# A change to a kernel

A Trainium2 kernel in raw Bass. Each change is traced through the code before it is run; then its result is given, and at the end why.

## The inputs

From the reference program:

~~~python
kernel_name = 'mk_gnn_ffn_d1_gnn_r16_6a6ccc'
~~~

The reference program's inputs, by name, type and shape:

~~~text
x: float32 [3125, 768]
src: int32 [50000]
dst: int32 [50000]
L0_gnn_W0: float32 [768, 768]
L0_gnn_al0: float32 [12, 64]
L0_gnn_ar0: float32 [12, 64]
L0_gnn_b0: float32 [768]
L0_gnn_W1: float32 [768, 768]
L0_gnn_al1: float32 [12, 64]
L0_gnn_ar1: float32 [12, 64]
L0_gnn_b1: float32 [768]
L0_gnn_W2: float32 [768, 768]
L0_gnn_al2: float32 [1, 768]
L0_gnn_ar2: float32 [1, 768]
L0_gnn_b2: float32 [768]
L0_ffn_Wr: float32 [8, 768]
L0_ffn_Wi: float32 [8, 192, 768]
L0_ffn_bi: float32 [8, 192]
L0_ffn_Wo: float32 [8, 768, 192]
L0_ffn_bo: float32 [8, 768]
~~~

## The kernel

This version passes the check below. Parts that the changes do not touch are left out, as marked.

~~~python
from contextlib import ExitStack
import concourse.bass as bass
from concourse import mybir
F32 = mybir.dt.float32
F32R = mybir.dt.float32r
BF16 = mybir.dt.bfloat16
I32 = mybir.dt.int32
U32 = mybir.dt.uint32
U8 = mybir.dt.uint8
ALU = mybir.AluOpType
ACT = mybir.ActivationFunctionType
AX_X = mybir.AxisListType.X
P = 128
N, D = 3125, 768
NE = 50000
NB = -(-N // P)
# ... lines 17 to 19 left out
ET = -(-NE // P)
HEADS = (12, 12, 1)
HMAX = max(HEADS)
G = 5
# ... lines 24 to 29 stand in the diff
NG = V // G
NI = -(-NG // NBUF)
LAST_GROUPS = NG - (NI - 1) * NBUF
ROW = D + HMAX
# ... lines 34 to 38 left out
EX, FF = 8, 192
# ... lines 40 to 51 left out
class Chain:
    def __init__(self, eng, sem):
        self.eng, self.sem, self.base, self.turns = eng, sem, 0, 0
    def link(self, instruction):
        self.mark(instruction)
        self.follow()
    def mark(self, instruction):
        instruction.then_inc(self.sem, 1)
        self.base += 1
    def follow(self):
        self.eng.wait_ge(self.sem, self.base + self.turns)
    def enter(self, turn, per):
        self.start, self.per, self.turns = self.base, per, turn * per
# ... lines 65 to 77 left out
def gnn_ffn(nc, x, edges, gnn, ffn, out):
    with ExitStack() as ctx:
        def sb(name, shape, dt=F32):
            return ctx.enter_context(nc.sbuf_tensor(name, shape, dt))
        def sem(name):
            return ctx.enter_context(nc.semaphore(name))
# ... lines 84 to 86 left out
        local = nc.dram_tensor("local", (V, P), U8, kind="Internal").ap()
        mixed = [nc.dram_tensor(f"mixed{l}", (NPAD, D), F32, kind="Internal").ap() for l in range(3)]
        PS = ctx.enter_context(nc.psum_tensor("PS", [P, 8, 512], F32))
        with nc.sbuf_tensor("arena_h", [P, 2 * IN_ARENA * G * SLOT], BF16) as arena_h:
            pass
        arena = sb("arena", [P, IN_ARENA * G * SLOT])
        with nc.sbuf_tensor("W_rest_r", [P, 3, KC, D + 2 * HMAX], F32R) as W_rest_r:
            pass
        W = sb("W", [P, 3, KC, D + 2 * HMAX])
        with nc.sbuf_tensor("parts", [P, RING, 2, ROW], F32R) as parts:
            with nc.sbuf_tensor("S_weighted", [P, NBUF, G, P], F32) as S_weighted:
                pass
        with nc.sbuf_tensor("iota_i", [P, V], I32) as iota_i:
            pass
        with nc.sbuf_tensor("xT_rest", [P, 2, D], F32R) as xT_rest:
            with nc.sbuf_tensor("local_rows", [P, 4 * P], BF16) as local_rows:
                below = EX * 2 * 2 * HALF - KC * (D + 2 * HMAX) - 2 * D - 2 * P
                with nc.sbuf_tensor("below_W", [P, below], F32) as below_W:
                    with nc.sbuf_tensor("W_lead", [P, KC, D + 2 * HMAX], F32R) as W_lead:
# ... lines 106 to 116 left out
        token_i = sb("token_i", [P, NB], I32)
        token_of = sb("token_of", [P, NS], I32)
        target_of = sb("target_of", [P, NS], I32)
        gate_of = sb("gate_of", [P, NS])
        place_of = sb("place_of", [P, TOP, NB], I32)
        expert_at = sb("expert_at", [1, NS // 2, 4], I32)
# ... lines 123 to 126 left out
        iota_row = sb("iota_row", [P, P])
        eps = sb("eps", [P, 2])
        src_k = sb("src_k", [P, V], I32)
# ... lines 130 to 136 stand in the diff
        ert = sb("ert", [P, NB, HMAX])
        erp = sb("erp", [P, NB * 3 * 2 * HMAX], BF16)
        gm = sb("gm", [P, HMAX])
        gmb = sb("gmb", [P, 2, HMAX])
        with nc.sbuf_tensor("place_first", [P, TOP, EARLY, P], BF16) as place_first:
            pass
        S = sb("S", [P, NBUF, G, P], F32R)
        with nc.sbuf_tensor("local_b", [P, NBUF, G * P], U8) as local_b:
            with nc.sbuf_tensor("ST_b", [P, NBUF, G * P], BF16) as ST_b:
                pass
        ST = sb("ST", [P, NBUF, G, P])
        with nc.sbuf_tensor("place_last", [P, TOP, NB - EARLY, P], BF16) as place_last:
            pass
        apart = sb("apart", [P, G, P])
        wt = sb("wt", [P, NBUF, G, HMAX])
        wu = sb("wu", [P, G, 2 * HMAX])
# ... lines 153 to 155 left out
        local_codes = sb("local_codes", [P, 4 * P], U8)
        sums = sb("sums", [P, D])
# ... lines 158 to 167 left out
        s_rows_k = sem("s_rows_k"); s_rows_f = sem("s_rows_f"); s_turned = sem("s_turned"); s_tables = sem("s_tables")
# ... lines 169 to 180 left out
        s_gmT = sem("s_gmT"); s_diag = sem("s_diag"); s_gmB = sem("s_gmB"); s_erm = sem("s_erm")
        s_leading = sem("s_leading"); s_rest = sem("s_rest"); s_ones = sem("s_ones")
        s_tick = sem("s_tick")
# ... lines 184 to 190 stand in the diff
        s_lg = sem("s_lg"); s_kept = [sem(f"s_kept{j}") for j in range(LN_OUT)]
        s_kept_x2 = [sem(f"s_kept_x2{j}") for j in range(LN_IN)]
        s_d = sem("s_d"); s_e = sem("s_e"); s_pairs = sem("s_pairs"); s_ranks = sem("s_ranks")
# ... lines 194 to 199 left out
        s_dve = sem("s_dve"); s_acts = sem("s_acts"); s_pool = sem("s_pool"); s_den = sem("s_den"); s_tick_act = sem("s_tick_act"); s_tick_dve = sem("s_tick_dve")
        flat_PS = PS[:, :, :].rearrange("p b n -> p (b n)")
        AHEAD = U
        def sweep_nodes(eng, stages, chain=None, per=0, count=NB, rolled=True, start=0):
            def steps(i, ts):
# ... lines 205 to 208 left out
            if not rolled:
                steps(None, range(-max(lead for _, lead in stages), count - min(lead for _, lead in stages)))
                return
            steps(None, range(start - max(lead for _, lead in stages), 2))
            trips = (count - 4) // 2
            with eng.Fori(1, 1 + trips) as i:
                if chain:
                    chain.enter(i - 1, per)
                steps(i, (0, 1))
            if chain:
                chain.leave(trips)
            steps(None, range(2 + 2 * trips, count - min(lead for _, lead in stages)))
        def free_again(eng, b, sem, l):
            if b.reuse:
                eng.wait_ge(sem, b.n + (NB * l - 1))
# ... lines 224 to 230 stand in the diff
            return PS[:, b:b + 2, :].rearrange("p b n -> p (b n)")
        def sum_width(l):
            return D + max(HEADS[l], 2)
# ... lines 234 to 246 left out
        def edge_heads(l, jj, n=1):
            return group_rows(l, jj)[:, :, D:D + n * HEADS[l]]
        def group_bank(jj):
# ... lines 250 to 255 stand in the diff
            return group_bank(jj)[:, 2 * P:2 * P + G * HEADS[l]].rearrange("p (g h) -> p g h", g=G)
        def split_before(l):
            left_out = [sum(at >= LAST_GROUPS * G for at in x) for x in SPLIT[:l]]
            return NI * sum(len(x) for x in SPLIT[:l]) - sum(left_out)
        def uses(jj):
            return NI if jj < LAST_GROUPS else NI - 1
# ... lines 262 to 265 left out
        def bk_f():
            return prep(V, V)
        def entered():
            return prep(2 * V, V)[0:NB - 1]
        def rows_f():
            return prep(3 * V, 4 * 2 * P)
        def tile_ends():
            return gate[:, 48:56].bitcast(I32)
# ... lines 274 to 279 left out
        def held_sums(b):
            return flat_W[:, bass.ds((b % HELD) * D + W_REST, D)]
# ... lines 282 to 292 left out
        def ln_banks(b):
            return flat_banks(2 * ((b + 1) % 2))
# ... lines 295 to 348 left out
        def _(sp):
# ... lines 350 to 370 left out
            def copy_x(b):
                sp.dma_start(out[bass.ds(b.row0(), b.rows), :], x[bass.ds(b.row0(), b.rows), :]).then_inc(s_base, 16)
            for l in range(3):
                if l:
                    sp.wait_ge(s_agg, V * l + AHEAD - 2 * G)
# ... lines 376 to 391 left out
                for g in range(0, NG, 2):
                    groups = min(2, NG - g)
# ... lines 394 to 413 left out
            sp.wait_ge(s_agg, V * 3 + AHEAD - 2 * G)
            for b in range(early):
                load_sums(b)
            sp.wait_ge(s_agg, V * 3 + AHEAD - G)
# ... lines 418 to 434 left out
        def _(pool):
# ... lines 436 to 455 left out
            pool.sem_inc(s_tick)
            for c in range(4):
                n = min(P, V - c * P)
                nc.gpsimd.indirect_dma_start(ek[0:n, c * 2 * P:(c + 1) * 2 * P], None, edges[:, :],
                                             bass.IndirectOffsetOnAxis(tki[0:n, c:c + 1], 0)).then_inc(s_rows_k, 16)
            def store(l):
                def run(b):
# ... lines 463 to 465 left out
                    pool.sem_inc(s_tick)
                    nc.gpsimd.dma_start(table[l][bass.ds(b.row0(), P), 0:table_width(l)],
                                        zr(b.q, table_width(l))).then_inc(s_stored[b.q], 16)
                    if l == 1:
                        nc.gpsimd.dma_start(out[bass.ds(b.row0(), P), :], last_bias[:, :], accum_op=ALU.add).then_inc(s_bias_added, 16)
                    if l == 2:
                        nc.gpsimd.dma_start(out[bass.ds(b.row0(), P), :], zr(b.q, D), accum_op=ALU.add).then_inc(s_x_kept[b.q], 16)
                return run
            def keep_rows(b):
                pool.wait_ge(s_turnable, b + 1)
                pool.sem_inc(s_tick)
# ... lines 477 to 482 left out
            def add_to_tokens(n):
# ... lines 484 to 492 left out
                pool.sem_inc(s_tick)
                nc.gpsimd.indirect_dma_start(out[:, :], bass.IndirectOffsetOnAxis(
                    target_of[:, n:n + 1].bitcast(U32), 0), zr(n % 2, D), None, compute_op=ALU.add).then_inc(s_added[n % 2], 16)
            for l in range(3):
# ... lines 497 to 508 left out
                pool.sem_inc(s_tick)
                for k in range(V):
                    pool.wait_ge(s_agg, V * l + k + 1)
# ... lines 512 to 514 left out
                    nc.gpsimd.indirect_dma_start(
                        edge_row(l, k % U)[:, 0:table_width(l)], None, table[l][:, :],
                        bass.IndirectOffsetOnAxis(src_k[:, k:k + 1].bitcast(U32), 0)).then_inc(s_z[k % U], 16)
# ... lines 518 to 530 left out
        def _(act):
# ... lines 532 to 544 left out
            def make_xT(l, banks):
                def xt(b):
                    act.wait_ge(s_xTp, b.n + (NB * l + 1))
                    free_again(act, b, s_zp, l)
                    nc.scalar.activation(xT_lead(b.q), banks(b.q)[:, 0:D], ACT.Copy).then_inc(s_xT, 1)
# ... lines 550 to 563 left out
            def lead_of_W(l, ks):
                if l:
                    act.wait_ge(s_waug, KC + l)
                for k in ks:
                    if l == 0:
                        act.wait_ge(s_waug, k + 1)
                    nc.scalar.activation(W_lead[:, k, 0:z_width(l)], W[:, l, k, 0:z_width(l)], ACT.Copy).then_inc(s_W_lead, 1)
            def node_sweep(l):
                xt = make_xT(l, lambda q: turned_banks(l, q))
                finish_rows = make_finish(l)
                def copy_z(b):
# ... lines 575 to 580 left out
                    nc.scalar.activation(zr(b.q, z_width(l)), flat_banks(4 + 2 * b.q)[:, 0:z_width(l)],
                                         ACT.Copy).then_inc(s_zr, 1)
# ... lines 583 to 589 left out
            def edge_sweep(l):
                H = HEADS[l]
                def leading(g, i, jj):
                    for j in range(G):
# ... lines 594 to 598 left out
                        if H > 1:
                            act.wait_ge(s_msg, g * G + (V * l + j + 1))
                        else:
                            act.wait_ge(s_exp, g + (NG * l + 1))
                        act.wait_ge(s_agg, U * i + (V * l + at + 1))
                        if H > 1:
                            nc.scalar.activation(parts[:, n, 0, 0:D + H], row[:, 0:D + H], ACT.Copy).then_inc(s_leading, 1)
                        else:
                            weight = row[:, D:D + 1]
                            nc.scalar.activation(parts[:, n, 0, D:D + 2], weight.broadcast_to([P, 2]), ACT.Copy)
                            nc.scalar.activation(parts[:, n, 0, 0:D], row[:, 0:D], ACT.Copy,
                                                 scale=weight).then_inc(s_leading, 1)
                def close_blocks(g):
                    lo, hi = nc.values_load_multi_w_load_instructions(
                        b_g[0:1, bass.ds(g, 1), 0:2].rearrange("o g j -> o (g j)"),
                        engines=[mybir.EngineType.Activation], min_val=0, max_val=NB,
                        skip_runtime_bounds_check_because="b(k) is a sum of NB - 1 comparisons")[1]
                    with act.If(lo < hi):
                        with act.Fori(lo, hi) as b:
# ... lines 618 to 624 stand in the diff
                    act.sem_inc(s_tick_act)
                    nc.scalar.activation(den[:, :, :].rearrange("p b h -> p (b h)")[:, bass.ds(b * H, H)],
                                         at[:, 1, total - H:total], ACT.Copy).then_inc(s_den, 1)
                    act.wait_ge(s_sums_st, b * 16 + 16 * (NB * l + 1))
                    act.sem_inc(s_tick_act)
                    home = held_sums(b) if l == 2 else sums[:, :]
                    nc.scalar.activation(home.rearrange("p (c n) -> p c n", c=2), at[:, :, 0:HALF], ACT.Copy).then_inc(s_sums, 1)
                    act.wait_ge(s_sums, b + (NB * l + 1))
# ... lines 633 to 639 stand in the diff
                    if H > 1:
                        nc.scalar.activation(weights_of(l, jj), wt[:, jj, :, 0:H], ACT.Exp)
                    nc.scalar.activation(edge_heads(l, jj), wt[:, jj, :, 0:H], ACT.Exp).then_inc(s_exp, 1)
                def one_hots(g, jj):
                    act.wait_ge(s_agg, G * g + (V * l + AHEAD - (NBUF - 1) * G))
                    if l or not isinstance(g, int) or g:
                        act.wait_ge(s_S, g + NG * l)
                    for j in range(G):
                        o = nc.scalar.activation(apart[:, j, :], iota_row[:, :], ACT.Abs, scale=-1.0,
                                                 bias=dst_k[:, bass.ds(g * G + j, 1)])
                    o.then_inc(s_apart, 1)
                    act.wait_ge(s_apart, g + (NG * sum(h > 1 for h in HEADS[:l]) + 1))
                    nc.scalar.activation(S[:, jj, :, :], apart[:, :, :], ACT.Relu, scale=-1.0,
                                         bias=ones[:, 0:1]).then_inc(s_S, 1)
                def body(i, last, first=False):
                    groups = LAST_GROUPS if last else NBUF
                    for jj in range(groups):
                        g = NBUF * i + jj
                        leading(g, i, jj)
                        if not (last and jj == groups - 1):
                            weights(g + 1, (jj + 1) % NBUF)
                        if jj or not first:
                            close_blocks(g - 1)
                        if H > 1 and (not last or jj + 2 < groups):
                            one_hots(g + 2, (jj + 2) % NBUF)
# ... lines 665 to 669 left out
                body(0, False, first=True)
                with act.Fori(1, NI - 1) as i:
                    body(i, False)
                body(NI - 1, True)
                if l < 2:
                    make_finish(l + 1)(Block(0))
                close_blocks(NG - 1)
                if l < 2:
                    act.wait_ge(s_agg, V * (l + 1) + AHEAD)
# ... lines 679 to 695 left out
            def turned_rows(b):
# ... lines 697 to 699 left out
                nc.scalar.activation(ln_xT(b), ln_banks(b)[:, 0:D], ACT.Copy).then_inc(s_xT, 1)
            def logits_rows(b):
# ... lines 702 to 704 left out
                nc.scalar.activation(logits_turned(b), ln_banks(b)[0:EX, 7 * P:8 * P], ACT.Copy).then_inc(s_lgT_rows, 1)
# ... lines 706 to 717 left out
            for j in range(TOP):
                act.wait_ge(s_slotted, j + 1)
                nc.scalar.activation(numbers()[:, 1, j], at_slot()[:, j], ACT.Copy,
# ... lines 721 to 724 left out
            def copy_xT(b):
                act.wait_ge(s_xgTp, b.n + 1)
                if b.reuse:
                    act.wait_ge(s_up, b.n - 1)
                nc.scalar.activation(token_xT(b.q), flat_banks(0)[:, 0:D], ACT.Copy).then_inc(s_xgT, 1)
            sweep_nodes(act, [(gelu, 0), (copy_xT, 1)], count=NS)
# ... lines 731 to 737 stand in the diff
            pe.wait_ge(s_prep, 1)
            nc.tensor.matmul(PS[:, 0, 0:NB - 1], ones[:, :], tiles_below(), start=True, stop=True)
            nc.tensor.matmul(PS[0:NB - 1, 1, 4:5], tiles_below(), ones[:, 0:1], start=True, stop=True).then_inc(s_cnt, 1)
            pe.wait_ge(s_prep, 2)
            nc.tensor.matmul(PS[:, 4, 0:V], ones[0:NB - 1, :], entered(), start=True, stop=True)
            for c in range(4):
                n = min(P, V - c * P)
                last = nc.tensor.matmul(PS[0:n, 1, c:c + 1], entered()[:, c * P:c * P + n], ones[0:NB - 1, 0:1],
                                        start=True, stop=True)
            last.then_inc(s_tk, 1)
            pe.wait_ge(s_rows_f, 1)
            for j in range(2):
                for c in range(4):
                    n = min(P, V - c * P)
                    last = nc.tensor.transpose(PS[:, 2 + j, c * P:c * P + n],
                                               rows_f()[0:n, (2 * c + j) * P:(2 * c + j + 1) * P], ident[0:n, 0:n])
            last.then_inc(s_turned, 1)
            def turn_rows(l, banks):
                def turn(b):
# ... lines 757 to 763 stand in the diff
                    o.then_inc(s_xTp, 1)
                return turn
            def node_sweep(l):
# ... lines 767 to 789 left out
                H = HEADS[l]
# ... lines 791 to 793 left out
                pe.wait_ge(s_diag, l + 1)
                nc.tensor.matmul(PS[:, 7, P:P + H], ones[0:H, :], gmb[0:H, 0, 0:H], start=True, stop=True).then_inc(s_gmB, 1)
            def edge_sweep(l):
# ... lines 797 to 819 stand in the diff
                        pe.wait_ge(s_rest, len(SPLIT[l]) * i + (n + 1 + split_before(l)))
                        onehot = S[:, jj, j, :]
                        rows = [parts[:, n, part, :] for part in range(2)]
                    else:
# ... lines 824 to 858 stand in the diff
            def turn(b):
                pe.wait_ge(s_turnable, b + 1)
                if b >= 2:
# ... lines 862 to 866 left out
            def logits(b):
# ... lines 868 to 875 left out
            def ranks(b0, b1, part):
                pe.wait_ge(s_pairs, part)
# ... lines 878 to 881 left out
            for b in range(NB + 4):
                if 2 <= b <= NB + 1:
                    logits(b - 2)
# ... lines 885 to 891 stand in the diff
                    turn(b)
                if b == NB - 3:
                    ranks(0, EARLY, 1)
# ... lines 895 to 915 left out
            def turn_tokens(b):
# ... lines 917 to 919 left out
                for k in range(KC):
                    o = nc.tensor.transpose(flat_banks(0)[:, k * P:(k + 1) * P], token_rows(b.n)[:, k * P:(k + 1) * P],
                                            ident[:, :])
                o.then_inc(s_xgTp, 1)
            def up(b):
                if b.q == 0:
                    experts[:] = nc.values_load_multi_w_load_instructions(
                        expert_at[0:1, bass.ds(b.turn, 1), 0:3].rearrange("o s j -> o (s j)"),
                        engines=[mybir.EngineType.PE], min_val=0, max_val=EX - 1,
# ... lines 929 to 934 left out
                for k in range(KC):
                    o = nc.tensor.matmul(to, token_xT(b.q)[:, k * P:(k + 1) * P], WiT[:, k, bass.ds(e * FF, FF)],
                                         start=(k == 0), stop=(k == KC - 1))
                o.then_inc(s_up, 1)
            def down(b):
# ... lines 940 to 942 left out
                flat = WoT[:, :, :, :, :].rearrange("p e c j d -> p (e c j d)")
                for c in range(2):
                    for j, rows in ((0, FH), (1, FH + 1)):
                        o = nc.tensor.matmul(PS[:, 4 + 2 * b.q + c, 0:HALF], hT(b.q)[0:rows, j * P:(j + 1) * P],
                                             flat[0:rows, bass.ds(e * (2 * D) + (2 * c + j) * HALF, HALF)],
# ... lines 948 to 964 left out
        def _(dve):
            dc = Chain(dve, s_dve)
            link = dc.link
            dve.wait_ge(s_const, 12)
            def augment(l, k, j):
                H = HEADS[l]
                link(nc.vector.tensor_tensor(product, W[:, l, k, 0:D], vectors(l, j), ALU.mult))
                link(nc.vector.tensor_reduce(W[:, l, k, D + j * H:D + (j + 1) * H],
                                             product.rearrange("p (h d) -> p h d", h=H), AX_X, ALU.add))
            product = x2(0)
            def augment_first(ks):
                for k in ks:
                    for j in range(2):
                        augment(0, k, j)
                    dve.sem_inc(s_waug, 1)
            tail = V - 3 * P
            enter, enter_at, visit = gate[:, 8:8 + NB - 1], gate[0:NB - 1, 80:81], gate[:, 84:88]
# ... lines 982 to 984 left out
            link(nc.vector.tensor_scalar(enter, iota_f()[:, 0:NB - 1], float(P), float(P), ALU.mult, ALU.add))
            link(nc.vector.tensor_scalar(visit, iota_row[:, 0:4], float(P), own[:, 0:1], ALU.mult, ALU.add))
            link(nc.vector.tensor_scalar(late, visit[0:tail, 3:4], float(VISITS), 1000.0 * P, ALU.is_ge, ALU.mult))
# ... lines 988 to 990 left out
            below = rows_f()[:, 0:(NB - 1) * 4].rearrange("p (b c) -> p b c", c=4)
            link(nc.vector.tensor_tensor(below, ends_f.unsqueeze(1).broadcast_to([P, NB - 1, 4]),
                                         enter.unsqueeze(2).broadcast_to([P, NB - 1, 4]), ALU.is_lt))
            nc.vector.tensor_reduce(tiles_below(), below, AX_X, ALU.add).then_inc(s_prep, 1)
# ... lines 995 to 998 left out
            link(nc.vector.scalar_tensor_tensor(out=enter, in0=iota_f()[:, 0:NB - 1], scalar=1.0, in1=PS[:, 0, 0:NB - 1],
# ... lines 1000 to 1005 left out
            link(nc.vector.tensor_tensor(tile[:, 0:3], visit[:, 0:3], PS[:, 1, 0:3], ALU.subtract))
            link(nc.vector.tensor_tensor(tile[0:tail, 3:4], visit[0:tail, 3:4], PS[0:tail, 1, 3:4], ALU.subtract))
            nc.vector.tensor_scalar(gate[:, 0:3].bitcast(U32), tile[:, 0:3], float(ET - 1), None, ALU.min).then_inc(s_tki, 1)
            nc.vector.tensor_scalar(gate[0:tail, 3:4].bitcast(U32), tile[0:tail, 3:4], float(ET - 1), None, ALU.min).then_inc(s_tki, 1)
            link(nc.vector.tensor_scalar(base[:, 0:3], PS[:, 1, 0:3], float(P), None, ALU.mult))
            link(nc.vector.scalar_tensor_tensor(out=base[0:tail, 3:4], in0=PS[0:tail, 1, 3:4], scalar=float(P), in1=late,
                                                op0=ALU.mult, op1=ALU.add))
            link(nc.vector.tensor_copy(bk_f(), PS[:, 4, 0:V]))
            link(nc.vector.tensor_copy(b_k[0:1, 0:V], bk_f()[0:1, :]))
            link(nc.vector.memset(b_k[0:1, V:V + 1], NB))
            starts = b_k[0:1, 0:V].rearrange("o (g j) -> o g j", j=G)
# ... lines 1017 to 1024 stand in the diff
            dve.wait_ge(s_rows_k, 16 * 4)
            three = 3 * 2 * P
            link(nc.vector.tensor_copy(rows_f()[:, 0:three], rows_f()[:, 0:three].bitcast(I32)))
            link(nc.vector.tensor_copy(rows_f()[0:tail, three:], rows_f()[0:tail, three:].bitcast(I32)))
            dve.sem_inc(s_rows_f, 1)
            augment_first((5,))
            for c in range(4):
                n = min(P, V - c * P)
                link(nc.vector.tensor_scalar(local_rows[0:n, c * P:(c + 1) * P], rows_f()[0:n, (2 * c + 1) * P:(2 * c + 2) * P],
                                             base[0:n, c:c + 1], -1.0, ALU.subtract, ALU.max))
# ... lines 1035 to 1037 left out
            def tables():
                dve.wait_ge(s_turned, 1)
                link(nc.vector.tensor_copy(src_k[:, :], PS[:, 2, 0:V]))
                link(nc.vector.scalar_tensor_tensor(out=dst_k[:, :], in0=bk_f(), scalar=-float(P), in1=PS[:, 3, 0:V],
                                                    op0=ALU.mult, op1=ALU.add))
                if V > VISITS:
                    link(nc.vector.memset(dst_k[:, VISITS:V], NO_NODE))
                dve.sem_inc(s_tables, 1)
            W_parts = [(l, k, j) for l in (1, 2) for k in range(KC) for j in range(2)]
            def augment_next(b):
# ... lines 1048 to 1051 left out
                if W_parts:
                    l, k, j = W_parts.pop(0)
                    augment(l, k, j)
                    if (k, j) == (KC - 1, 1):
                        dve.sem_inc(s_waug, 1)
# ... lines 1057 to 1060 left out
            def moments(b, rows):
# ... lines 1062 to 1064 left out
                dve.sem_inc(s_tick_dve)
                nc.vector.bn_aggr(st[:, 12:14], st[:, 0:12]).then_inc(s_stat, 1)
            def normalise(b, rows, k):
# ... lines 1068 to 1070 left out
                link(nc.vector.tensor_scalar(xr(b.q), rows, st[:, 12:13], st[:, 15:16], ALU.subtract, ALU.mult))
            def den_flat(l):
                return den[:, :, :].rearrange("p b h -> p (b h)")[:, 0:NB * HEADS[l]]
            def denominators(l, first=0, last=NB):
                some = den_flat(l)[:, first * HEADS[l]:last * HEADS[l]]
                dve.wait_ge(s_den, NB * l + last)
                link(nc.vector.tensor_scalar(some, some, 1.0e-37, None, ALU.max))
                link(nc.vector.reciprocal(some, some))
            def divided(b, u, l):
                H = HEADS[l]
                u = u.rearrange("p (h d) -> p h d", h=H)
                return nc.vector.tensor_tensor(
                    u, u, den_flat(l)[:, bass.ds(b.n * H, H)].unsqueeze(2).broadcast_to([P, H, D // H]), ALU.mult)
            def rest_of_W(l, ks, done):
                for n, k in enumerate(ks):
                    dve.wait_ge(s_W_lead, KC * l + done + n + 1)
                    nc.vector.tensor_tensor(W_low(l, k), W[:, l, k, 0:z_width(l)], f32(W_lead[:, k, 0:z_width(l)]),
                                            ALU.subtract).then_inc(s_W_rest, 1)
            def node_sweep(l):
                H = HEADS[l]
# ... lines 1091 to 1100 left out
                def finish(b):
# ... lines 1102 to 1109 left out
                    dve.sem_inc(s_rows, 1)
                    dve.sem_inc(s_in_used, 1)
                def end(b):
                    dve.wait_ge(s_zr, b.n + (NB * l + 1))
                    el, er = zr(b.q, D + H)[:, D:D + H], zr(b.q, D + 2 * H)[:, D + H:D + 2 * H]
                    nc.vector.tensor_copy(ert_flat(l)[:, bass.ds(b.n * H, H)], er)
                    link(nc.vector.tensor_tensor(gm[0:b.rows, 0:H], gm[0:b.rows, 0:H], el[0:b.rows], ALU.max))
                    if H > 1:
                        link(nc.vector.tensor_scalar(er, el, SLOPE, None, ALU.mult))
                    dve.sem_inc(s_tab, 1)
                def rest_of_rows(b):
                    dve.wait_ge(s_xT, b.n + (NB * l + 1))
                    nc.vector.tensor_tensor(xT_rest[:, b.q, :], turned_banks(l, b.q)[:, 0:D], f32(xT_lead(b.q)),
                                            ALU.subtract).then_inc(s_xT_rest, 1)
# ... lines 1124 to 1126 left out
                else:
# ... lines 1128 to 1132 left out
                    dve.wait_ge(s_agg, V * l + AHEAD - G)
# ... lines 1134 to 1144 left out
                else:
                    stages = [(finish, 1), (end, -1), (begin, 2), (rest_of_rows, 1)]
                    sweep_nodes(dve, stages, dc, 2 * (4 + (2 if H > 1 else 1)), start=2)
                dve.wait_ge(s_gmT, l + 1)
                link(nc.vector.tensor_reduce(gmb[0:H, 1, 0:1], PS[0:H, 7, 0:P], AX_X, ALU.max))
                nc.vector.tensor_scalar(gmb[0:H, 0, 0:H], ident[0:H, 0:H], gmb[0:H, 1, 0:1], None,
                                        ALU.mult).then_inc(s_diag, 1)
# ... lines 1152 to 1156 left out
                if H > 1:
                    link(nc.vector.tensor_reduce(shift[:, :], PS[:, 7, P:P + H], AX_X, ALU.max))
                    link(nc.vector.tensor_scalar(shift[:, :], shift[:, :], 0.0, None, ALU.max))
                    link(nc.vector.tensor_tensor(first, ert3, highest, ALU.add))
                    link(nc.vector.scalar_tensor_tensor(out=first, in0=first, scalar=SLOPE, in1=first, op0=ALU.mult, op1=ALU.max))
                    link(nc.vector.tensor_scalar(first, first, -1.0, shift[:, 0:1], ALU.mult, ALU.add))
                    link(nc.vector.scalar_tensor_tensor(out=second, in0=ert3, scalar=SLOPE, in1=first, op0=ALU.mult, op1=ALU.add))
                    link(nc.vector.tensor_tensor(first, ert3, first, ALU.add))
                else:
                    link(nc.vector.tensor_copy(first, ert3))
                    link(nc.vector.tensor_tensor(ert3, ert3, highest, ALU.add))
                    link(nc.vector.scalar_tensor_tensor(out=second, in0=ert3, scalar=SLOPE, in1=ert3, op0=ALU.mult, op1=ALU.max))
                part = [erp[:, 0:NB * 6 * H].rearrange("p (b j h) -> p b j h", b=NB, j=3)[:, :, j, :] for j in range(3)]
                link(nc.vector.tensor_copy(part[0], e3))
                link(nc.vector.tensor_tensor(e3, e3, part[0], ALU.subtract))
                link(nc.vector.tensor_copy(part[1], e3))
                nc.vector.tensor_tensor(part[2], e3, part[1], ALU.subtract).then_inc(s_erm, 1)
            def edge_sweep(l):
                H = HEADS[l]
                def turned(g, i, jj):
                    dve.wait_ge(s_lb[jj // 2], 16 * i + 16 * (uses(jj - jj % 2) * l + 1))
                    nc.vector.tensor_scalar(ST_b[:, jj, :], local_b[:, jj, :], own_code[:, 0:1], None,
                                            ALU.is_equal).then_inc(s_ST, 1)
# ... lines 1180 to 1196 stand in the diff
                    def both_logits():
                        dve.wait_ge(s_er, g + (NG * l + 1))
                        for j in range(jj * G, (jj + 1) * G):
                            dve.wait_ge(s_z[j], 16 * i + 16 * (uses(jj) * l + 1))
                        dc.mark(nc.vector.scalar_tensor_tensor(out=wu[:, :, 0:2 * H], in0=edge_heads(l, jj, 2), scalar=shift[:, 0:1],
                                                               in1=er, op0=ALU.subtract, op1=ALU.add))
                    def higher():
                        dc.follow()
# ... lines 1205 to 1211 stand in the diff
                    if H > 1:
                        z = row[:, 0:D].rearrange("p (h d) -> p h d", h=H)
                        a = weights_of(l, jj)[:, j, :].unsqueeze(2).broadcast_to([P, H, D // H])
                        nc.vector.tensor_tensor(z, z, a, ALU.mult).then_inc(s_msg, 1)
                    elif at in SPLIT[l]:
                        nc.vector.tensor_scalar(S[:, jj, j, :], columns(jj), dst_k[:, bass.ds(g * G + j, 1)], None,
                                                ALU.is_equal).then_inc(s_msg, 1)
                        rest(g, i, jj, j)
                    else:
                        nc.vector.tensor_scalar(S_weighted[:, jj, j, :], columns(jj), dst_k[:, bass.ds(g * G + j, 1)],
                                                row[:, D:D + 1], ALU.is_equal, ALU.mult).then_inc(s_msg, 1)
                def rest(g, i, jj, j):
# ... lines 1224 to 1227 left out
                    high, low = (parts[:, n, part, :] for part in range(2))
                    if H > 1:
                        nc.vector.tensor_tensor(low[:, 0:D + H], row[:, 0:D + H], f32(high[:, 0:D + H]), ALU.subtract).then_inc(s_rest, 1)
                    else:
                        weight = row[:, D:D + 1]
                        nc.vector.tensor_tensor(low[:, D:D + 2], weight.broadcast_to([P, 2]), f32(high[:, D:D + 2]), ALU.subtract)
                        nc.vector.scalar_tensor_tensor(out=low[:, 0:D], in0=row[:, 0:D], scalar=weight,
                                                       in1=f32(high[:, 0:D]), op0=ALU.mult, op1=ALU.subtract).then_inc(s_rest, 1)
                def weigh(g, i, jj, steps, turn_next):
                    dve.wait_ge(s_exp, g + (NG * l + 1))
                    if H == 1:
                        dve.wait_ge(s_agg, G * g + (V * l + G))
                    for j in range(G):
                        message(g, i, jj, j)
                        if H > 1 and j >= 2 and jj * G + j - 2 in SPLIT[l]:
# ... lines 1243 to 1252 stand in the diff
                        more = jj + 1 < left
                        steps = exponents(g + 1, i + (jj + 1) // NBUF, (jj + 1) % NBUF) if more else None
                        weigh(g, i, jj, steps, left > NBUF + jj)
                if H == 1:
                    for jj in range(NBUF):
                        o = nc.vector.tensor_copy(columns(jj), iota_row[:, :])
                    dc.link(o)
                for jj in range(NBUF - 1):
                    turned(jj, 0, jj)
                turned(NBUF - 1, 0, NBUF - 1)
                if H > 1:
                    rest_of_W(l + 1, K_ORDER[:-1], 0)
                if H == 1:
# ... lines 1266 to 1269 left out
                    dc.link(o)
                for step in exponents(0, 0, 0):
                    step()
                if H == 1:
                    for q in range(2):
                        dve.wait_ge(s_x_kept[q], 16 * (NB // 2 + 1 - q))
                    for jj in range(2, NBUF):
                        o = nc.vector.memset(group_rows(l, jj)[:, :, D + 1:D + 2], 1.0)
# ... lines 1278 to 1284 stand in the diff
                body(NI - 1, LAST_GROUPS)
            for l in range(3):
                node_sweep(l)
                edge_sweep(l)
            def bound(b):
# ... lines 1290 to 1292 left out
                nc.vector.scalar_tensor_tensor(out=st[:, 14:15], in0=st[:, 12:13], scalar=-1.0, in1=st[:, 15:16],
                                               op0=ALU.mult, op1=ALU.mult).then_inc(s_bound, 1)
            def summed(b):
# ... lines 1296 to 1299 left out
                nc.vector.scalar_tensor_tensor(out=u, in0=u, scalar=den_flat(2)[:, b:b + 1], in1=ln_kept(b),
                                               op0=ALU.mult, op1=ALU.add).then_inc(s_summed, 1)
# ... lines 1302 to 1314 left out
            def constants():
                link(ts(rising, iota_row[:, 0:EX], -1.0, float(EX), ALU.mult, ALU.add))
                link(ts(real, own[:, 0:1], float(LAST), None, ALU.is_lt))
# ... lines 1318 to 1320 left out
                link(ts(spare, iota_row[:, 0:NS], 0.0, own[:, 0:1], ALU.mult, ALU.add))
                link(ts(spare, spare, float(NPAD), None, ALU.add))
                odd_spare = spare.rearrange("p (i s) -> p i s", s=2)[:, :, 1]
                link(ts(odd_spare, odd_spare, float(P), None, ALU.add))
                link(ts(routing("spare_number"), spare, 1.0, None, ALU.add))
            def choose(b0, b1, choices):
# ... lines 1327 to 1338 left out
                for j in choices:
                    link(reduce(v[j], scores, AX_X, ALU.max))
                    link(tt(t, scores, over_experts(v[j]), ALU.is_equal))
                    link(tt(t, t, ranked, ALU.mult))
                    link(reduce(best, t, AX_X, ALU.max))
                    link(tt(one[:, j], ranked, over_experts(best), ALU.is_equal))
                    if j == 0:
                        link(nc.vector.scalar_tensor_tensor(out=of_blocks(routing("lg")), in0=one[:, 0], scalar=-3.0e38, in1=scores,
                                                            op0=ALU.mult, op1=ALU.add))
# ... lines 1348 to 1350 left out
                if b1 == NB:
                    last = one[:, :, n - 1, :]
# ... lines 1353 to 1355 left out
            def places_of_pairs(b0, b1, part):
# ... lines 1357 to 1359 left out
                dve.wait_ge(s_ranks, part)
# ... lines 1361 to 1372 left out
            def places_in_slots(b0, b1):
# ... lines 1374 to 1385 left out
                if b1 == NB:
                    last = place[:, :, b1 - b0 - 1:b1 - b0]
# ... lines 1388 to 1409 left out
            dve.sem_inc(s_d, 1)
# ... lines 1411 to 1432 left out
            for j in range(TOP):
# ... lines 1434 to 1436 left out
                tt(numbers()[:, 0, j], at_slot()[:, j], iota_row[:, 0:NB].unsqueeze(2).broadcast_to(shape),
                   ALU.mult).then_inc(s_onehots, 1)
                one_hot_places(EARLY, NB, place_last, j)
                dve.sem_inc(s_late_places, 1)
# ... lines 1441 to 1472 left out
            for j in range(TOP):
                shape = [P, 3, NB, NS]
                tt(at_gate()[:, :, j], at_slot()[:, j].unsqueeze(1).broadcast_to(shape),
                   gates_bank[:, :, j].unsqueeze(3).broadcast_to(shape), ALU.mult).then_inc(s_gated, 1)
# ... lines 1477 to 1483 left out
            def copy_y(b):
# ... lines 1485 to 1489 left out
                nc.vector.tensor_scalar(zr(b.q, D).rearrange("p (c d) -> p c d", c=2),
                                        PS[:, 4 + 2 * b.q:6 + 2 * b.q, 0:HALF], gate_of[:, bass.ds(b.n, 1)], None,
                                        ALU.mult).then_inc(s_y, 1)
# ... lines 1493 to 1498 left out
            def add_bias(b):
                if b.q == 0:
                    owners[:] = nc.values_load_multi_w_load_instructions(
                        expert_at[0:1, bass.ds(b.turn, 1), 1:3].rearrange("o s j -> o (s j)"),
                        engines=[mybir.EngineType.DVE], min_val=0, max_val=EX - 1,
# ... lines 1504 to 1544 left out
~~~

## The check

Each version is built for the chip and then run in the instruction-level simulator with its race detector on. The run must end, and the outputs must be finite and agree with the reference within bounds. A version can fail by a data race, a semaphore race, a deadlock, NaN or inf, wrong values, a read of memory that it has not written, or a refusal by the build. The simulator fills memory that was never written with NaN and refuses most reads of bytes that still belong to an earlier tile.

## Change 1, to the kernel above

~~~diff
--- before.py
+++ after.py
@@ -24,6 +24,8 @@
 NBUF = 4
 IN_ARENA = 3
 ER_LEAD = 3
+LOW = 256
+FREE = 3
 U = G * NBUF
 VISITS = ET + NB - 1
 V = -(-VISITS // G) * G
@@ -130,7 +132,7 @@
         dst_k = sb("dst_k", [P, V])
         b_k = sb("b_k", [1, V + 1], I32)
         b_g = sb("b_g", [1, NG, 4], U8)
-        b_of = sb("b_of", [1, NG + ER_LEAD, 8], U8)
+        b_of = sb("b_of", [1, NG, 8], I32)
         ends = sb("ends", [1, NB], I32)
         turns = sb("turns", [1, NS], U8)
         erm = sb("erm", [P, NB, 2 * HMAX])
@@ -184,7 +186,7 @@
         s_z = [sem(f"s_z{j}") for j in range(U)]
         s_dl = sem("s_dl"); s_local = sem("s_local"); s_lb = [sem(f"s_lb{j}") for j in range(NBUF // 2)]
         s_S = sem("s_S"); s_apart = sem("s_apart"); s_ST = sem("s_ST"); s_er = sem("s_er"); s_pre = sem("s_pre")
-        s_exp = sem("s_exp"); s_msg = sem("s_msg"); s_agg = sem("s_agg"); s_acc_free = sem("s_acc_free")
+        s_exp = sem("s_exp"); s_msg = sem("s_msg"); s_agg = sem("s_agg"); s_acc_free = [sem(f"s_acc_free{l}") for l in range(3)]
         s_sums = sem("s_sums"); s_sums_st = sem("s_sums_st")
         s_router = sem("s_router"); s_summed = sem("s_summed"); s_turnable = sem("s_turnable")
         s_ln_in = [sem(f"s_ln_in{j}") for j in range(LN_IN)]; s_bound = sem("s_bound")
@@ -224,7 +226,7 @@
         def W_low(l, k):
             return W_rest_r[:, l, k, 0:z_width(l)]
         def turned_banks(l, q):
-            return flat_banks(2 * ((q + l) % 2))
+            return flat_banks(2 * ((q + min(l, 1)) % 2))
         def z_width(l):
             return D + 2 * HEADS[l]
         def flat_banks(b):
@@ -250,6 +252,8 @@
             return PS[:, 4 + jj, :]
         def er_of(l, jj):
             return group_bank(jj)[:, 0:G * 2 * HEADS[l]].rearrange("p (g h) -> p g h", g=G)
+        def er_parts(jj):
+            return group_bank(jj)[:, 0:G * 6].rearrange("p (g h) -> p g h", g=G)
         def columns(jj):
             return group_bank(jj)[:, P:2 * P]
         def weights_of(l, jj):
@@ -618,7 +622,7 @@
                             close(b)
                 def close(b):
                     end = act.value_load(ends[0:1, bass.ds(b, 1)], min_val=0, max_val=V)
-                    odd = (b + l) % 2
+                    odd = b % 2
                     at = flat_PS[:, bass.ds(odd * 1024, 1024)].rearrange("p (c n) -> p c n", c=2)
                     total = HALF + max(H, 2)
                     act.wait_ge(s_agg, end + (V * l + AHEAD))
@@ -633,7 +637,7 @@
                     act.wait_ge(s_den, b + (NB * l + 1))
                     act.sem_inc(s_tick_act)
                     nc.scalar.activation(at[:, :, 0:total], zeros[:, :].unsqueeze(2).broadcast_to([P, 2, total]),
-                                         ACT.Copy).then_inc(s_acc_free, 1)
+                                         ACT.Copy).then_inc(s_acc_free[l], 1)
                     act.dma_start(mixed[l][bass.ds(b * P, P), :], home).then_inc(s_sums_st, 16)
                 def weights(g, jj):
                     act.wait_ge(s_pre, g + (NG * l + 1))
@@ -731,7 +735,8 @@
         @block.tensor
         def _(pe):
             pe.sem_inc(s_agg, AHEAD)
-            pe.sem_inc(s_acc_free, 2)
+            for l in range(3):
+                pe.sem_inc(s_acc_free[l], FREE)
             pe.sem_inc(s_sums_st, 16)
             pe.sem_inc(s_y, 2)
             pe.wait_ge(s_const, 12)
@@ -757,7 +762,7 @@
                     pe.wait_ge(s_rows, b.n + (NB * l + 1))
                     free_again(pe, b, s_xT_rest, l)
                     if l and b.fixed and b.n < 2:
-                        pe.wait_ge(s_acc_free, NB * l + 1 + b.n)
+                        pe.wait_ge(s_acc_free[l - 1], NB + FREE - 1 + b.n)
                     for k in range(KC):
                         o = nc.tensor.transpose(banks(b.q)[:, k * P:(k + 1) * P], xr(b.q)[:, k * P:(k + 1) * P],
                                                 ident[:, :])
@@ -797,23 +802,36 @@
                 H = HEADS[l]
                 for bank in range(4):
                     nc.tensor.matmul(PS[:, bank, :], zeros_h[:, 0:P], zeros_h[:, :], start=True, stop=True)
-                def blocks_of(g):
+                def words_of(g):
                     return nc.values_load_multi_w_load_instructions(
-                        b_of[0:1, bass.ds(g, 1), 0:G].rearrange("o i j -> o (i j)"), engines=[mybir.EngineType.PE],
-                        min_val=0, max_val=NB - 1,
+                        b_of[0:1, g:g + 1, 0:G].rearrange("o i j -> o (i j)"), engines=[mybir.EngineType.PE],
+                        min_val=0, max_val=LOW * NB,
                         skip_runtime_bounds_check_because="b(k) is a sum of NB - 1 comparisons")[1]
-                def er_of_edges(g, jj, j, b):
+                def now(word):
+                    return (word & (LOW - 1)).with_bounds(min_val=0, max_val=NB + FREE - 2)
+                def later(word):
+                    return (word >> 8).with_bounds(min_val=0, max_val=NB - 1)
+                def er_of_edges(g, j, b):
+                    jj = g % NBUF
                     if j == 0:
                         pe.wait_ge(s_ST, g + (NG * l + 1))
-                    for part in range(3):
+                    if H == 1:
+                        o = nc.tensor.matmul(er_parts(jj)[:, j, :], ST_b[:, jj, j * P:(j + 1) * P],
+                                             erp[:, bass.ds(b * 6, 6)], start=True, stop=True)
+                    for part in range(3 if H > 1 else 0):
                         o = nc.tensor.matmul(er_of(l, jj)[:, j, :], ST_b[:, jj, j * P:(j + 1) * P],
                                              erp[:, bass.ds(b * (6 * H) + part * 2 * H, 2 * H)],
                                              start=(part == 0), stop=(part == 2))
                     if j == G - 1:
                         o.then_inc(s_er, 1)
-                def add_up(g, i, jj, j, b):
+                def add_up(g, j, word):
+                    i, jj = g // NBUF, g % NBUF
                     at = jj * G + j
-                    odd = (b + l) % 2
+                    closed = now(word)
+                    if H > 1 and j == 0:
+                        pe.wait_ge(s_S, g + (NG * l + 1))
+                    pe.wait_ge(s_acc_free[l], closed)
+                    bank = pe.snap((closed % 2) * 1024)
                     flat = PS[:, :, :].rearrange("p b n -> p (b n)")
                     if at in SPLIT[l]:
                         n = SPLIT[l].index(at)
@@ -824,35 +842,25 @@
                         pe.wait_ge(s_msg, g * G + (V * l + j + 1))
                         onehot = f32(S[:, jj, j, :]) if H > 1 else S_weighted[:, jj, j, :]
                         rows = [edge_row(l, at)]
-                    pe.wait_ge(s_acc_free, b + (NB * l + 1))
-                    if H > 1 and j == 0:
-                        pe.wait_ge(s_S, g + (NG * l + 1))
                     for c, n in ((0, HALF), (1, sum_width(l) - HALF)):
                         for row in rows:
-                            o = nc.tensor.matmul(flat[:, bass.ds(odd * 1024 + 512 * c, n)], onehot,
+                            o = nc.tensor.matmul(flat[:, bass.ds(bank + 512 * c, n)], onehot,
                                                  row[:, c * HALF:c * HALF + n], start=False, stop=True, skip_group_check=True)
                     o.then_inc(s_agg, 1)
-                def body(i, last):
-                    groups = LAST_GROUPS if last else NBUF
-                    for jj in range(groups):
-                        g = NBUF * i + jj
-                        ahead = not last or jj + ER_LEAD < groups
-                        now = blocks_of(g)
-                        for j in range(G):
-                            add_up(g, i, jj, j, now[j])
-                            if j == 0 and ahead:
-                                later = blocks_of(g + ER_LEAD)
-                            if j in (1, 3) and ahead:
-                                for n in ((0, 1), (2, 3, 4))[j // 2]:
-                                    er_of_edges(g + ER_LEAD, (jj + ER_LEAD) % NBUF, n, later[n])
+                def sums(g):
+                    words = words_of(g)
+                    for j in range(G):
+                        add_up(g, j, words[j])
+                        if j in (1, 3) and g + ER_LEAD < NG:
+                            for n in ((0, 1), (2, 3, 4))[j // 2]:
+                                er_of_edges(g + ER_LEAD, n, later(words[n]))
                 pe.wait_ge(s_erm, l + 1)
                 for g in range(ER_LEAD):
-                    now = blocks_of(g)
+                    words = words_of(g)
                     for j in range(G):
-                        er_of_edges(g, g, j, now[j])
-                with pe.Fori(0, NI - 1) as i:
-                    body(i, False)
-                body(NI - 1, True)
+                        er_of_edges(g, j, (now(words[j]) - (FREE - 1)).with_bounds(min_val=0, max_val=NB - 1))
+                for g in range(NG):
+                    sums(g)
             for l in range(3):
                 node_sweep(l)
                 edge_sweep(l)
@@ -885,7 +893,7 @@
                 if b >= 4:
                     logits_back(b - 4)
                 if b < 2:
-                    pe.wait_ge(s_acc_free, NB * 3 + 1 + b)
+                    pe.wait_ge(s_acc_free[2], NB + FREE - 1 + b)
                 if b < NB:
                     if b >= 2:
                         pe.wait_ge(s_lgT_rows, b - 1)
@@ -1017,8 +1025,10 @@
             link(nc.vector.memset(b_g[0:1, :, :], NB))
             link(nc.vector.tensor_copy(b_g[0:1, :, 0:1], starts[:, :, 0:1]))
             link(nc.vector.tensor_copy(b_g[0:1, 0:NG - 1, 1:2], starts[:, 1:NG, 0:1]))
-            link(nc.vector.memset(b_of[0:1, :, :], 0))
-            link(nc.vector.tensor_copy(b_of[0:1, 0:NG, 0:G], starts))
+            blocks, words = bk_f()[0:1, :].rearrange("o (g j) -> o g j", j=G), b_of[0:1, :, 0:G]
+            link(nc.vector.tensor_scalar(words, blocks, float(FREE - 1), None, ALU.add))
+            link(nc.vector.scalar_tensor_tensor(out=words[:, 0:NG - ER_LEAD], in0=blocks[:, ER_LEAD:], scalar=float(LOW),
+                                                in1=words[:, 0:NG - ER_LEAD], op0=ALU.mult, op1=ALU.add))
             link(nc.vector.tensor_copy(ends[0:1, 0:NB - 1], enter[0:1, :]))
             link(nc.vector.memset(ends[0:1, NB - 1:NB], V))
             augment_first((2, 3, 4))
@@ -1180,17 +1190,21 @@
                 def exponents(g, i, jj):
                     er = er_of(l, jj)
                     t, u = wt[:, jj, :, 0:H], wu[:, :, 0:H]
+                    both = wu[:, :, 2:4]
+                    def destination():
+                        dve.wait_ge(s_er, g + (NG * l + 1))
+                        dc.mark(nc.vector.tensor_reduce(both, er_parts(jj).rearrange("p g (t h) -> p g h t", t=3), AX_X, ALU.add))
                     def logits():
-                        dve.wait_ge(s_er, g + (NG * l + 1))
+                        dc.follow()
                         for j in range(jj * G, (jj + 1) * G):
                             dve.wait_ge(s_z[j], 16 * i + 16 * (uses(jj) * l + 1))
-                        dc.mark(nc.vector.tensor_tensor(u, edge_heads(l, jj), er[:, :, 0:H], ALU.add))
+                        dc.mark(nc.vector.tensor_tensor(u, edge_heads(l, jj), both[:, :, 0:1], ALU.add))
                     def leaky():
                         dc.follow()
                         dc.mark(nc.vector.scalar_tensor_tensor(out=u, in0=u, scalar=SLOPE, in1=u, op0=ALU.mult, op1=ALU.max))
                     def less_bound():
                         dc.follow()
-                        dc.mark(nc.vector.tensor_tensor(u, u, er[:, :, H:2 * H], ALU.subtract))
+                        dc.mark(nc.vector.tensor_tensor(u, u, both[:, :, 1:2], ALU.subtract))
                     def limit():
                         dc.follow()
                         nc.vector.tensor_scalar(t, u, 0.0, None, ALU.min).then_inc(s_pre, 1)
@@ -1205,7 +1219,7 @@
                         nc.vector.tensor_tensor(t, u, wu[:, :, H:2 * H], ALU.max).then_inc(s_pre, 1)
                     if H > 1:
                         return both_logits, higher
-                    return logits, leaky, less_bound, limit
+                    return destination, logits, leaky, less_bound, limit
                 def message(g, i, jj, j):
                     at = jj * G + j
                     row = edge_row(l, at)
@@ -1243,10 +1257,12 @@
                             rest(g, i, jj, j - 2)
                         if j == 1 and turn_next:
                             turned(g + NBUF, i + 1, jj)
-                        if steps and 1 <= j <= min(3, len(steps)):
+                        if steps and H > 1 and 1 <= j <= 2:
                             steps[j - 1]()
-                        if j == 3 and steps and H == 1:
-                            steps[3]()
+                        if steps and H == 1 and j <= 3:
+                            steps[j]()
+                        if steps and H == 1 and j == 3:
+                            steps[4]()
                 def body(i, left=NG):
                     for jj in range(min(NBUF, left)):
                         g = NBUF * i + jj
@@ -1278,7 +1294,7 @@
                     dc.link(o)
                 body(0)
                 with dve.Fori(1, NI - 2) as i:
-                    dc.enter(i - 1, (1 if H > 1 else 3) * NBUF)
+                    dc.enter(i - 1, (1 if H > 1 else 4) * NBUF)
                     body(i)
                 dc.leave(NI - 3)
                 body(NI - 2, NBUF + LAST_GROUPS)
~~~

### Trace

1. Inventory in diff order.
 - Constants LOW=256, FREE=3.
 - `b_of` goes from U8 [1, NG+3, 8] to I32 [1, NG, 8].
 - `s_acc_free` becomes three semaphores.
 - `turned_banks` parity uses min(l,1), on PSUM banks 0-3.
 - New view `er_parts` covers bank 4+jj, columns 0:30.
 - ACT `close` uses `b % 2` and increments `s_acc_free[l]`.
 - PE seeds each of them with 3, and the `turn` wait is rewritten.
 - PE edge sweep gets packed words, a single er matmul for H=1, moved waits, `snap` and Python unrolling.
 - The final-phase wait is rewritten.
 - DVE builds packed `b_of`.
 - DVE gains a `destination` step, its schedule changes, and the chain count goes from 3 to 4.

2. Sizes. NB=25, ET=391, VISITS=415, V=415, NG=83, NI=21, LAST_GROUPS=3, U=20. `b_of` grows from 688 to 2656 bytes in each partition. The total cannot be formed, since SLOT and several allocations are left out. Two semaphores are added to a set that the printed lines show under the 256 on the core, of which some are reserved.

3. Packing. `tensor_scalar(words, blocks, 2.0, None, ALU.add)` writes b(g,j)+2 over [1,83,5]. The next `link` adds 256*b(g+3,j) on groups 0..79: `blocks[:, ER_LEAD:]` has 80 groups and `words[:, 0:80]` has 80. The largest word is 24*256+26=6170, below `max_val=LOW*NB`=6400 and exact in fp32. The low byte is at most 26, so the addition never carries into the high part. Is the in-place read ordered? The first instruction is `link`ed, so its completion is awaited. `bk_f()` was filled by an earlier linked copy. The DVE converts integer operands, so int32 `in1` beside fp32 `in0` is legal. PE reads `b_of` only behind `s_erm`, raised by later DVE work. Groups 80..82 have a zero high part.

4. Unpacking. `now(word)` is word & 255 = b+2, bounds 0..26. `later(word)` is word >> 8 = b(g+3), bounds 0..24. The first three groups use now-2 = b. The later guard `g + ER_LEAD < NG` runs g=0..79 and covers groups 3..82. Before, `jj + ER_LEAD < groups` failed for all of the last trip, which gives the same set. No er group is missed or doubled.

5. Accumulator handshake. PE seeds 3; block b waits for b+2.
 - b=0 waits 2 and b=1 waits 3, so both pass on the seed.
 - b=2 waits 4, one close (block 0), the previous user of the pair.
 - b=24 waits 26, meaning 23 closes, so block 22 has been closed.
 - The bank is (b+2)%2 = b%2, and ACT reads `odd = b % 2`.
 The sides agree. ACT increments after zeroing, in block order. Can a wait be met by different increments? The seeds come on PE's own stream before its waits, and the remainder comes from one ACT stream in order, so each threshold names one close.

6. Layer boundary. The last block, 24, sits in pair 0 for each layer and block 23 in pair 1. For l=1 and l=2, `turned_banks(l,0)` is pair 1, and its wait is `s_acc_free[l-1] >= 27+b.n`: 27 = 3+24 closes, so block 23 is closed. b.n=1 uses pair 0 and waits for 28, all 25 closed. For l=2 the old form used pair 0 first, matching the old parity (24+1)%2=1; both sides flipped together. The final phase has `ln_banks(0)` = pair 1 with wait 27, then pair 0 with 28, which matches. Does a new layer start with an unguarded seed? Its first add_up comes after its node sweep, whose turns 0 and 1 needed all closes of the prior layer. Layer 0 has no prior closes.

7. Zero matmuls on banks 0..3 at the start of an edge sweep. The last turned rows (b=24, q=0) now sit in pair 1 for l=2. Their readers are `xt` and `rest_of_rows`; z matmuls need those results. The PE waits there are in left-out lines, but they count blocks, not banks, so the flip does not affect them.

8. Reordered PE waits. The `s_S` and `s_acc_free` waits now precede the `s_rest`/`s_msg` wait. All lie between the same matmuls. Could an earlier wait block something its producer needs? PE issues no matmul and no increment between them in either order, so the set of waits in front of the matmul is unchanged, and neither cycle nor race can come from the order.

9. H=1 er matmul. `erp[:, bass.ds(b * 6, 6)]` covers three parts of two columns, laid out (b j h). The output is `er_parts(jj)[:, j, :]`, 6 columns, 30 in all, below `columns` at 128. Each uses start=True; the Trainium skill's PSUM page says that this clears bits over the bank but not data, so j=0..3 and the DVE-written columns survive. Nothing accumulates in these banks now. Operands are both bf16.

10. `destination`. The view "p g (t h) -> p g h t" gives [128,5,2,3]; reduction over the innermost dimension leaves [128,5,2], which fits `wu[:, :, 2:4]` (wu has 24 columns). One PSUM input, fp32. The column order puts t outermost, so h=0 sums columns 0,2,4 and h=1 sums 1,3,5, the two terms formerly at `er[:,:,0:H]` and `er[:,:,H:2H]`. The values equal the old three-part accumulation.

11. Timing of step 0. In `weigh(g)` at j=0, `destination` for g+1 waits `s_er >= g+2+NG*l`. PE made that group in `sums(g-2)` at j=3, which needs messages of no group later than g-2. For g=0 and 1 the lead loop supplies groups 1 and 2. For g=2, group 3 comes from `sums(0)`, whose messages were issued in weigh(0). No cycle.

12. Overwrites. `both` of group g is last read by `less_bound` at j=3 of weigh(g-1); `limit` follows it by semaphore, then comes the next `destination`. `logits` then writes u in column 0, after `dc.follow()` on `destination`; `destination` is a later DVE instruction than `limit`, so that wait covers `limit`'s read of u too. PE rewrites bank 4+(g+1)%4 for group g+5 in `sums(g+2)`, behind `s_msg` of g+2, issued after that group's exponent chain was followed. Different banks meanwhile: PE writes g+3's bank while DVE reads the banks of g and g+1.

13. Chain count. H=1 marks: destination, logits, leaky, less_bound = 4, times NBUF = 16; `enter(i - 1, 4*NBUF)` matches. H>1 keeps one mark. Steps for H=1 are called at j=0,1,2,3 and then steps[4] at 3, all five once. H>1 calls steps[0] and [1] at j=1,2.

14. Unrolled PE. Indices g, i and jj are integers: `s_rest` count at g=82 uses i=20, jj=2, the same formulas as before. The many loads and `snap` results need registers; how they are recycled is not printed, and the Trainium skill does not say. Bank offsets reach at most 1024+512+396, inside 4096.

15. Weighing. No fault follows from the printed lines. The riskiest new access is the add_up matmul at `bank + 512 * c`, closed by `pe.wait_ge(s_acc_free[l], closed)` with its seed of 3 and ACT's matching `b % 2`. Residual risks are space (+1968 bytes) and registers in the build. The forecast is a pass.

Verdict before the run: it passes the check (chance of passing: 76 in 100).

### Result

The version passed the check.

## Why change 1 passed

A near version failed with a data race:

~~~text
RaceCondition: Single-core race (core 0)
WRITE(ST) without proper synchronization with prior op WRITE(ST) that updates s_rows_k to 32, but this WRITE only waited on s_rows_k >= 0. The prior op is SDMA packets on SWDGE queue 0 (qPoolDynamic) engines 0,1,2,3,4,5,6,7,8,9,10,11,12,13,14,15 (#1 on engine 0).
Prior Instruction I-613 :  PL DMACopy out=[dt.int32@ST_set+1501:[[2560, 128], [1, 256]]] in=[dt.int32@in_edges_set:[[256, 391], [1, 256]], dt.uint32@gate_set+1:[[96, 128], [1, 1]], R[Pool_last_index_611]] queue=qPoolDynamic mode=Copy oob_is_err=True cce_op=AluOpType.bypass single_packet=False ant_dge_precooked=False  update:S[s_rows_k]+=16
[cut]
~~~

From that version to this one (the hunks that bear on the fault; 9 others are left out):

~~~diff
--- before.py
+++ after.py
@@ -1027,15 +1026,8 @@
             link(nc.vector.tensor_copy(b_g[0:1, :, 0:1], starts[:, :, 0:1]))
             link(nc.vector.tensor_copy(b_g[0:1, 0:NG - 1, 1:2], starts[:, 1:NG, 0:1]))
-            blocks = bk_f()[0:1, :].rearrange("o (g j) -> o g j", j=G)
-            words, odd = b_of[0:1, :, 0:G], rows_f()[0:1, 0:V].rearrange("o (g j) -> o g j", j=G)
-            odd_i = rows_f()[0:1, V:2 * V].bitcast(I32).rearrange("o (g j) -> o g j", j=G)
-            link(nc.vector.tensor_scalar(odd_i, starts, 1, None, ALU.bitwise_and))
-            link(nc.vector.tensor_copy(odd, odd_i))
-            link(nc.vector.scalar_tensor_tensor(out=odd, in0=odd, scalar=float(EVEN_BANK - ODD_BANK), in1=blocks,
-                                                op0=ALU.mult, op1=ALU.add))
-            link(nc.vector.tensor_scalar(odd, odd, float(ODD_BANK + 1), None, ALU.add))
-            link(nc.vector.tensor_copy(words, odd))
-            link(nc.vector.scalar_tensor_tensor(out=words[:, 0:NG - ER_LEAD], in0=blocks[:, ER_LEAD:], scalar=float(LATER),
-                                                in1=odd[:, 0:NG - ER_LEAD], op0=ALU.mult, op1=ALU.add))
+            blocks, words = bk_f()[0:1, :].rearrange("o (g j) -> o g j", j=G), b_of[0:1, :, 0:G]
+            link(nc.vector.tensor_scalar(words, blocks, float(FREE - 1), None, ALU.add))
+            link(nc.vector.scalar_tensor_tensor(out=words[:, 0:NG - ER_LEAD], in0=blocks[:, ER_LEAD:], scalar=float(LOW),
+                                                in1=words[:, 0:NG - ER_LEAD], op0=ALU.mult, op1=ALU.add))
             link(nc.vector.tensor_copy(ends[0:1, 0:NB - 1], enter[0:1, :]))
             link(nc.vector.memset(ends[0:1, NB - 1:NB], V))
~~~

The place where this could break most easily is the DVE code that packs `b_of` while the Pool gathers of edge rows are in flight. Here the packing writes only `words`, a view of the separate tensor `b_of`. It reads `bk_f()`, which is `prep(V, V)`, offsets 415 to 829. `rows_f()` is `prep(3 * V, 4 * 2 * P)`, offsets 1245 to 2268, and the DVE next touches it after `dve.wait_ge(s_rows_k, 16 * 4)`.

The near version used `rows_f()[0:1, 0:V]` and `rows_f()[0:1, V:2 * V]` as scratch before that wait. The message names I-613, writing `ST_set+1501` for 256 elements. 1245+256=1501, so this is the c=1 gather, which brings `s_rows_k` to 32. `odd_i` spans 1660 to 2074 and overlaps its 1501 to 1756; `odd` spans 1245 to 1659 and overlaps it too. The message does not name the second write. It is likely the first of the two, the `odd_i` one, and it had waited only for `s_rows_k >= 0`.

The deciding rule is that DMA data has landed only once its completion semaphore has its full count (the DMA skill page). The message applies it to two writes. The handshake with `FREE` and `b % 2` also agrees on both sides: block 24 waits for 26, which is 23 closes.

On a chip. No chip run of this version is shown, and a pass in the simulator leaves that open.

The trace in hindsight. The forecast was right. Steps 3 to 6 carried most of the weight: packing, unpacking, the seed of 3 and the bank parity recount correctly. Step 3 named the safe operands `bk_f()` and `b_of`, but never asked whether the packing touches memory that the `s_rows_k` gathers are filling, the hazard shown by the near version. Step 15 instead ranked the `add_up` bank as riskiest. Step 7 rested on left-out PE waits ("they count blocks, not banks"), and steps 2 and 14 left space and registers open; the result settles that both fit in the build. The second-layer parity and the chain count of 16 are consistent with the pass.

To carry over. When setup code on a compute engine packs a table, compute the offsets of each scratch view and compare them with the destinations of DMAs still in flight. Where they overlap, a wait for the DMA's full semaphore count before the write removes the race, but the write still destroys what the DMA brought unless that has been read; packing without a view on those bytes, as this version does, avoids both.
